# A change to a kernel

A Trainium2 kernel in raw Bass. Each change is traced through the code before it is run; then its result is given, and at the end why.

## The inputs

From the reference program:

~~~python
kernel_name = 'mk_macaron_d1_jaxref_r4_6227c6'
_drawn_inputs = setup_inputs
def setup_inputs(seed: int=0):
    np.random.seed(seed)
    _w = jnp.asarray
    def _L0_attn_setup():
        import jax, jax.numpy as jnp
        import numpy as np
        LAMBDA_0 = 1.0
        EPS = 1e-06
        key = jax.random.key(seed)
        ks = jax.random.split(key, 5)
        B, T, D, H = (4, 512, 256, 128)
        x = jax.random.normal(ks[0], (B, T, D), dtype=jnp.float32)
        Wq = jax.random.normal(ks[1], (H, D), dtype=jnp.float32) * D ** (-0.5)
        Wk = jax.random.normal(ks[2], (H, D), dtype=jnp.float32) * D ** (-0.5)
        Wv = jax.random.normal(ks[3], (H, D), dtype=jnp.float32) * D ** (-0.5)
        Wo = jax.random.normal(ks[4], (D, H), dtype=jnp.float32) * H ** (-0.5)
        bq = jnp.zeros((H,), jnp.float32)
        bk = jnp.zeros((H,), jnp.float32)
        bv = jnp.zeros((H,), jnp.float32)
        bo = jnp.zeros((D,), jnp.float32)
        return {'x': x, 'Wq': Wq, 'bq': bq, 'Wk': Wk, 'bk': bk, 'Wv': Wv, 'bv': bv, 'Wo': Wo, 'bo': bo}
    _L0_attn_in = _L0_attn_setup()
    def _L0_ffn_setup():
        import jax, jax.numpy as jnp
        import numpy as np
        EMB = 256
        FF = 4 * EMB
        def _ternary(w):
            scale = jnp.maximum(jnp.mean(jnp.abs(w)), 1e-08)
            w_t = jnp.clip(jnp.round(w / scale), -1.0, 1.0)
            return w + jax.lax.stop_gradient(w_t - w)
        key = jax.random.key(seed)
        kx, k1, k2, kb1, kb2 = jax.random.split(key, 5)
        x = jax.random.normal(kx, (4, 512, EMB), dtype=jnp.float32)
        lim1 = 1.0 / np.sqrt(EMB)
        lim2 = 1.0 / np.sqrt(FF)
        W1 = jax.random.uniform(k1, (FF, EMB), jnp.float32, -lim1, lim1)
        b1 = jax.random.uniform(kb1, (FF,), jnp.float32, -lim1, lim1)
        W2 = jax.random.uniform(k2, (EMB, FF), jnp.float32, -lim2, lim2)
        b2 = jax.random.uniform(kb2, (EMB,), jnp.float32, -lim2, lim2)
        return {'x': x, 'W1': W1, 'b1': b1, 'W2': W2, 'b2': b2}
    _L0_ffn_in = _L0_ffn_setup()
    _d = {'L0_attn_x': _L0_attn_in['x'], 'L0_attn_Wq': _L0_attn_in['Wq'], 'L0_attn_bq': _L0_attn_in['bq'], 'L0_attn_Wk': _L0_attn_in['Wk'], 'L0_attn_bk': _L0_attn_in['bk'], 'L0_attn_Wv': _L0_attn_in['Wv'], 'L0_attn_bv': _L0_attn_in['bv'], 'L0_attn_Wo': _L0_attn_in['Wo'], 'L0_attn_bo': _L0_attn_in['bo'], 'L0_ffn_W1': _L0_ffn_in['W1'], 'L0_ffn_b1': _L0_ffn_in['b1'], 'L0_ffn_W2': _L0_ffn_in['W2'], 'L0_ffn_b2': _L0_ffn_in['b2']}
    _x0 = _d['L0_attn_x']
    _d['L0_attn_x'] = jax.random.normal(jax.random.fold_in(jax.random.key(seed), 1), (8, 1024, 256), dtype=_x0.dtype)
    del _x0
    return _d
def setup_inputs(seed=0):
    import zlib
    import numpy as np
    out = dict(_drawn_inputs(seed))
    spreads = {'L0_attn_bq': (0.0, 0.1),
     'L0_attn_bk': (0.0, 0.1),
     'L0_attn_bv': (0.0, 0.1),
     'L0_attn_bo': (0.0, 2.0)}
    factors = {'L0_ffn_b1': 8.0, 'L0_ffn_b2': 200.0}
    for name, (base, spread) in spreads.items():
        noise = np.random.default_rng([zlib.crc32(name.encode()), seed]).standard_normal(out[name].shape)
        drawn = base * np.exp(spread * noise) if base else spread * noise
        out[name] = jnp.asarray(drawn.astype(out[name].dtype))
    for name, factor in factors.items():
        out[name] = (out[name] * factor).astype(out[name].dtype)
    return out
~~~

## The kernel

This version passes the check below. Parts that the changes do not touch are left out, as marked.

~~~python
from contextlib import ExitStack
import concourse.bass as bass
from concourse import mybir
F32 = mybir.dt.float32
F16 = mybir.dt.float16
ALU = mybir.AluOpType
ACT = mybir.ActivationFunctionType
AX_X = mybir.AxisListType.X
P = 128
BATCH, T, D = 8, 1024, 256
H = 128
FF = 1024
# ... lines 13 to 19 left out
NP = BATCH * CHUNKS
# ... lines 21 to 26 left out
W = 32
# ... lines 28 to 38 left out
def steps(eng, count, body, head=3, tail=1):
# ... lines 40 to 50 left out
def constants(nc, ctx, c):
    def sb(name, shape, dt=F32):
        return ctx.enter_context(nc.sbuf_tensor(name, shape, dt))
    c.w1 = sb("w1_ternary", [P, DC, FF], F16)
    c.w2 = sb("w2_ternary", [P, FC, D], F16)
    c.b1 = sb("b1_columns", [P, FC])
    c.hb2 = sb("half_b2_rows", [P, D])
    c.ident = sb("ident", [P, P])
    c.ident16 = sb("ident16", [P, P], F16)
# ... lines 60 to 65 left out
class Preparation:
    def __init__(self, nc, ctx, a, c, ps):
        def tmp(name, shape, dt=F32):
            return ctx.enter_context(nc.sbuf_tensor(name, shape, dt))
        def sem(name):
            return ctx.enter_context(nc.semaphore(name))
# ... lines 72 to 81 left out
        self.ps = ps
        self.w_in = [sem("prep_w1_in"), sem("prep_w2_in")]
        self.small_in = sem("prep_small_in")
        self.abs_done = sem("prep_abs_done")
        self.dve = sem("prep_dve_chain")
        self.links = 0
# ... lines 88 to 96 stand in the diff
                     ).then_inc(self.w_in[i], 16)
    def load_small(self, sp):
        sp.dma_start(self.c.b1[:], self.a["b1"]).then_inc(self.small_in, 16)
        sp.dma_start(self.b2_rows[:], self.a["b2"].partition_broadcast(P)).then_inc(self.small_in, 16)
    def absolute(self, act):
        nc = self.nc
        for i in range(2):
            act.wait_ge(self.w_in[i], 16)
            for half in (slice(0, 1024), slice(1024, 2048)):
# ... lines 106 to 112 left out
    def sums(self, v, i):
        nc = self.nc
        for h in range(2):
            v.wait_ge(self.abs_done, 2 * i + h + 1)
            ins = nc.vector.tensor_reduce(
                self.part[:, i, 16 * h:16 * h + 16],
                self.absw[:, i, 1024 * h:1024 * h + 1024].rearrange("p (a b) -> p a b", b=64), AX_X, ALU.add)
# ... lines 120 to 126 stand in the diff
    def threshold(self, v, i):
        nc, thr = self.nc, self.thr
        v.wait_ge(self.mean_done, i + 1)
        self.link(v, nc.vector.tensor_scalar(thr[:, 0, i:i + 1], self.ps[i], 1e-8, 0.5, ALU.max, ALU.mult))
        self.link(v, nc.vector.tensor_scalar(thr[:, 1, i:i + 1], thr[:, 0, i:i + 1], -1.0, None, ALU.mult))
    def compare(self, v, i):
        self.link(v, self.nc.vector.tensor_scalar(self.below[:, i], self.raw[i][:], self.thr[:, 1, i:i + 1], None,
                                                  ALU.is_lt))
    def ternary(self, v, i):
# ... lines 136 to 142 stand in the diff
        nc.gpsimd.memset(c.eps[:], LN_EPS)
        nc.gpsimd.memset(c.plus_half[:], 0.5)
        nc.gpsimd.memset(self.mean_w[:], 1.0 / (FF * D))
        nc.gpsimd.memset(c.ident[:], 0.0)
        nc.gpsimd.memset(c.causal[:], 1.0).then_inc(self.pool, 1)
        pool.wait_ge(self.pool, 1)
        nc.gpsimd.affine_select(out=c.ident[:], in_=c.ident[:], compare_op=ALU.not_equal, fill=1.0,
                                base=0, pattern=[[1, P]], channel_multiplier=-1)
# ... lines 151 to 169 stand in the diff
    with ExitStack() as ctx:
        def sb(what, shape, dt=F32):
            return ctx.enter_context(nc.sbuf_tensor(f"{name}_{what}", shape, dt))
        def psum(what, shape, dt=F32):
            return ctx.enter_context(nc.psum_tensor(f"{name}_{what}", shape, dt))
        def sem(what):
            return ctx.enter_context(nc.semaphore(f"{name}_{what}"))
# ... lines 177 to 211 left out
        prep = Preparation(nc, ctx, a, c, [y[:, 0:1] for y in ps_y]) if a is not None else None
# ... lines 213 to 216 left out
        with nc.Block() as block:
            @block.sync
            def _(sp):
# ... lines 220 to 235 left out
            def _(v):
# ... lines 237 to 310 left out
            def _(pool):
                def rsqrt(st):
                    pool.wait_ge(stats_done, st.n + 1)
                    nc.gpsimd.tensor_tensor(ve[:], mv[:, :, 1], c.eps[:], ALU.add).then_inc(ve_done, 1)
# ... lines 315 to 321 left out
                def add_bias(st):
                    pool.wait_ge(x_in[st.s], 16 * (st.pair + 1))
                    wait(pool, xo_done, BT * (st.n - 1)) if not is_first(st) else None
                    nc.gpsimd.tensor_tensor(xb[st.s][:], x[st.s][:],
                                            c.hb2[:].unsqueeze(1).to_broadcast([P, BT, D]),
                                            ALU.add).then_inc(xb_done, 1)
# ... lines 328 to 337 left out
                if prep:
                    pool.wait_ge(xl_done, 1)
                    prep.leaf_constants(pool)
                    pool.wait_ge(prep.hb2_done, 1)
# ... lines 342 to 344 left out
            def _(act):
# ... lines 346 to 349 left out
                def gelu(st, f):
# ... lines 351 to 354 left out
                    nc.scalar.activation(ps_h[f % 4][:], ps_h[f % 4][:], ACT.Gelu,
                                         bias=c.b1[:, f:f + 1]).then_inc(g_done, 1)
# ... lines 357 to 376 left out
            def _(pe):
                def turn(st):
# ... lines 379 to 381 left out
                    for i, part in enumerate((xh, xl)):
                        for d in range(DC):
                            for t in range(BT):
                                ins = nc.tensor.transpose(ps_t[i][:, d, t * P:(t + 1) * P],
                                                          part[:, t, d * P:(d + 1) * P], c.ident16[:])
# ... lines 387 to 398 left out
                    ins.then_inc(h_done, 1)
                def second_product(st, t, half):
# ... lines 401 to 407 stand in the diff
                        for part in (hh, hl):
                            ins = nc.tensor.matmul(ps_y[t % 2][:], part[st.s][:, f, t * P:(t + 1) * P], c.w2[:, f],
# ... lines 410 to 412 left out
                def step(st):
                    first, last, prev = is_first(st), is_last(st, NBLOCK), st.later(-1)
                    for f in range(FC):
# ... lines 416 to 418 left out
                        if f == 5 and not last:
                            turn(st.later(1))
                    if not first:
                        second_product(prev, BT - 1, 1)
                if prep:
                    prep.mean(pe, 0)
# ... lines 425 to 431 stand in the diff
                        second_product(Step((NBLOCK - 1) // 2, (NBLOCK - 1) % 2), t, half)
def keys(nc, x1, m, c, a):
    x_v = x1.rearrange("(n c t) d -> n t c d", c=HC, t=P)
    uT_v = m.uT.rearrange("(c b) i j -> b i c j", b=BATCH)
    with ExitStack() as ctx:
        def sb(what, shape, dt=F32):
            return ctx.enter_context(nc.sbuf_tensor(f"keys_{what}", shape, dt))
        def psum(what, shape, dt=F32):
            return ctx.enter_context(nc.psum_tensor(f"keys_{what}", shape, dt))
        def sem(what):
            return ctx.enter_context(nc.semaphore(f"keys_{what}"))
# ... lines 443 to 493 left out
        with nc.Block() as block:
            @block.sync
            def _(sp):
# ... lines 497 to 520 left out
            def _(v):
# ... lines 522 to 547 left out
                def add_eps(st):
# ... lines 549 to 551 left out
                    nc.vector.tensor_scalar(m.knorm[:, bass.ds(st.n * HC, HC)], norm[:], NORM_EPS, None,
                                            ALU.add).then_inc(norm_eps_done, 1)
# ... lines 554 to 557 left out
                def prefix(st, j):
# ... lines 559 to 567 left out
                    nc.vector.tensor_tensor(m.KK[:, bass.ds(st.pair + (chunk + 1) * BATCH, 1), :],
                                            ps_p[st.s][:, j:j + 1], m.KK[:, bass.ds(st.pair + chunk * BATCH, 1), :],
                                            ALU.add).then_inc(kk_done, 1)
# ... lines 571 to 591 left out
            def _(pool):
                def rsqrt(st):
                    pool.wait_ge(stats_done, st.n + 1)
                    nc.gpsimd.tensor_tensor(ve[:], mv[:, :, 1], c.eps[:], ALU.add).then_inc(ve_done, 1)
# ... lines 596 to 608 left out
            def _(act):
# ... lines 610 to 641 left out
            def _(pe):
                def turn_a(st):
                    pe.wait_ge(xn_done, st.n + 1)
                    wait(pe, aT_done, 2 * st.n)
                    for j in range(HC):
                        for d in range(DC):
                            i = nc.tensor.transpose(ps_a[:, j, d], xn[:, j, d * P:(d + 1) * P], c.ident[:])
# ... lines 649 to 658 left out
                def turn_u(st):
                    wait(pe, uT_done, st.n)
                    for j in range(HC):
                        i = nc.tensor.transpose(ps_u[:, j], u[st.s][:, j], c.ident[:])
# ... lines 663 to 670 left out
                def step(st):
                    stage(st, -3, squares)
                    stage(st, -3, turn_u)
                    stage(st, 0, turn_a)
# ... lines 675 to 682 stand in the diff
    assert NSTEP == 16
# ... lines 684 to 690 stand in the diff
                                 "columns": [(COLUMNS, 0, 64)]}[end]]
QV_MAX = 6
BANKS = 4
def groups_of(w):
    n = 512 // w
    return n, NP // n
# ... lines 697 to 707 stand in the diff
        self.start, self.users = [], []
        for kind, _, w in plan:
            self.start.append(len(self.users))
            self.users += bank_users(kind, w)
    def emptied(self, n, engine):
        return self.users[:n].count(engine)
def y_fill(g):
    return max(2 * g - 1, 0)
def s_fill(g, count):
    return min(2 * g + 2, 2 * count - 1)
def factorise(nc, name, end, m, c, a=None):
    first_time = a is not None
    plan = make_plan(end, first_time)
    fills = Fills(plan)
    with ExitStack() as ctx:
        def sb(what, shape, dt=F32):
            return ctx.enter_context(nc.sbuf_tensor(f"{name}_{what}", shape, dt))
        def psum(what, shape, dt=F32):
            return ctx.enter_context(nc.psum_tensor(f"{name}_{what}", shape, dt))
        def sem(what):
            return ctx.enter_context(nc.semaphore(f"{name}_{what}"))
        KK, Tn, Tt, dinv, ndinv = m.KK, m.Tn, m.Tt, m.dinv, m.ndinv
        prod = sb("rank_one", [P, RW, W])
        mult = [sb(f"multipliers{i}", [P, W]) for i in range(2)]
        dl = sb("lane_dinv", [P, W])
        Y = [sb(f"Y{i}", [P, 512]) for i in range(2)]
# ... lines 734 to 745 left out
        YV = {w: sb(f"Yd_and_V{w}", [P, NP, w]) for w in (32, 64)}
        ps_lane = psum("ps_lane", [P, 2, 512])
        M = ps_lane[:].rearrange("p a (b x) -> p (a b) x", x=2 * W)
        ps = [psum(f"ps{i}", [P, 512]) for i in range(BANKS)]
# ... lines 750 to 754 left out
        chain = sem("lane_chain")
        leaf_done = sem("leaf_done")
        filled = sem("bank_filled")
# ... lines 758 to 763 stand in the diff
            ones_done = sem("ones_done")
            a_in = [sem(f"aT_in{s}") for s in range(2)]
            u_in = [sem(f"uT_in{s}") for s in range(2)]
# ... lines 767 to 773 left out
            v_stored = [sem(f"v_stored{s}") for s in range(2)]
        def span(o, w):
            return slice(o, o + w)
# ... lines 777 to 783 stand in the diff
                def load(n):
                    s = n % 2
# ... lines 786 to 812 left out
            def _(pool):
                def clear():
                    for i in range(NW - 1):
                        rows, cols = span(i * W, W), slice((i + 1) * W, P)
                        nc.gpsimd.memset(Tn[rows, :, cols], 0.0).then_inc(zeros, 1)
                        pool.wait_ge(zeros, 2 * i + 1)
                        rows, cols = span((i + 1) * W, W), slice(0, (i + 1) * W)
                        nc.gpsimd.memset(Tt[rows, :, cols], 0.0).then_inc(zeros, 1)
                        pool.wait_ge(zeros, 2 * i + 2)
                def qv(index, n, slot):
                    s = n % 2
                    pool.wait_ge(v_copied, n + 1)
                    if n > 1:
                        pool.wait_ge(v_stored[s], 16 * (n // 2))
                    nc.gpsimd.tensor_tensor(v_out[s][:], v_raw[s][:], bv[:].unsqueeze(1).to_broadcast([P, HC, H]),
                                            ALU.add).then_inc(v_done, 1)
                    pool.wait_ge(q_done, n + 1)
                    pool.wait_ge(u_in[s], 16 * (n // 2 + 1))
# ... lines 831 to 845 stand in the diff
                def note(ins):
                    links[0] += 1
                    ins.then_inc(chain, 1)
                    return links[0]
                def leaf(index, o):
                    r = leaf_number(o)
                    R = c.R[r % 2]
                    def multipliers(j):
                        for h in range(2):
                            lanes = slice(h * NP, (h + 1) * NP)
                            shape = [NP, W - 1 - j]
                            i = nc.vector.scalar_tensor_tensor(
                                out=mult[j % 2][lanes, j + 1 - h:W - h], in0=R[lanes, j, j + 1:W], scalar=-1.0,
                                in1=dl[lanes, j:j + 1].to_broadcast(shape), op0=ALU.mult, op1=ALU.mult)
                        return note(i)
                    v.wait_ge(leaf_in, r + 1)
                    v.wait_ge(act_emptied, fills.emptied(fills.start[index] + 1, "act"))
# ... lines 863 to 869 left out
                    for j in range(W - 1):
# ... lines 871 to 884 left out
                        if n:
                            v.wait_ge(chain, links[0])
                            i = nc.vector.tensor_tensor(prod[:, :n],
                                                        mult[j % 2][:, 2 * r0::2].unsqueeze(2).to_broadcast(shape),
                                                        R[:, j:j + 1, window].to_broadcast(shape), ALU.mult)
# ... lines 890 to 896 left out
                        if n:
                            v.wait_ge(chain, product)
                            note(nc.vector.tensor_tensor(M[:, r0:r0 + 1, window], M[:, r0:r0 + 1, window],
                                                         prod[:, :1], ALU.add))
                        v.wait_ge(chain, inverse)
                        scaled = multipliers(j + 1)
                        if n > 1:
                            note(nc.vector.tensor_tensor(M[:, r0 + 1:, window], M[:, r0 + 1:, window],
                                                         prod[:, 1:n], ALU.add))
                def leaf_out(index, o):
                    n = fills.start[index] + 4
                    v.wait_ge(filled, n + 1)
                    nc.vector.tensor_copy(dinv[span(o, W)], ps[n % BANKS][0:W, 0:NP])
# ... lines 910 to 922 stand in the diff
                        fill = fills.start[index] + s_fill(g, count)
                        v.wait_ge(filled, fill + 1)
                        nc.vector.tensor_tensor(KK[b2, pr, b2],
                                                ps[fill % BANKS][b2].rearrange("i (p j) -> i p j", p=n),
                                                KK[b2, pr, b2], ALU.add).then_inc(dve_emptied, 1)
                    v.wait_ge(dve_emptied, fills.emptied(fills.start[index], "dve"))
                    scale(0)
                    for g in range(count):
                        if g + 1 < count:
                            scale(g + 1)
                        update(g)
                for index, (kind, o, w) in enumerate(plan):
                    if kind == LEAF_IN:
                        leaf(index, o)
                    elif kind == LEAF_OUT:
                        leaf_out(index, o)
                    elif kind == SCHUR:
                        schur(index, o, w)
            @block.scalar
            def _(act):
                def empty(fill, dst, src):
                    act.wait_ge(filled, fill + 1)
                    nc.scalar.activation(dst, src, ACT.Copy).then_inc(act_emptied, 1)
                def reset_lanes():
                    nc.scalar.activation(M[:, :, W:], c.lane_ident[:], ACT.Copy).then_inc(lane_reset, 1)
                def leaf_in_(fill):
                    empty(fill, M[NP:, :, 0:W], ps[fill % BANKS][0:NP].rearrange("p (r x) -> p r x", x=W))
                def leaf_out(first, o):
                    for q in range(4):
                        fill, at = first + q, o + 8 * q
                        empty(fill, Tt[span(o, W), :, at:at + 8],
                              ps[fill % BANKS][0:W].rearrange("j (i p) -> j p i", i=8))
# ... lines 955 to 957 left out
                def turn_n(first, o):
                    for q in range(4):
                        fill, at = first + q, o + 8 * q
# ... lines 961 to 969 stand in the diff
                    if n > 1:
                        act.wait_ge(q_stored[s], 16 * (n // 2))
                        act.wait_ge(uq_done, n - 1)
                    nc.scalar.activation(qT[s][:], ps_q[:], ACT.Identity, bias=bq[:, 0:1]).then_inc(q_done, 1)
                    act.wait_ge(v_made, n + 1)
                    if n > 1:
                        act.wait_ge(v_done, n - 1)
                    nc.scalar.activation(v_raw[s][:], ps_v[:], ACT.Copy).then_inc(v_copied, 1)
                def block_out(first, w, at, dst):
                    n, count = groups_of(w)
                    for g in range(count):
                        fill = first + g
                        empty(fill, dst(slice(g * n, g * n + n)),
                              ps[fill % BANKS][at].rearrange("i (p j) -> i p j", p=n))
# ... lines 984 to 986 left out
                for index, (kind, o, w) in enumerate(plan):
                    first, b1, b2 = fills.start[index], span(o, w), span(o + w, w)
                    if kind == LEAF_IN:
                        leaf_in_(first)
                    elif kind == QV:
                        for i in range(w):
                            qv(o + i)
                    elif kind == DOTS:
                        empty(first, m.uq[:, o * HC:(o + w) * HC], ps[first % BANKS][:, :w * HC])
                    elif kind == LEAF_OUT:
                        leaf_out(first, o)
                    elif kind == TURN_N:
# ... lines 999 to 1004 stand in the diff
                        block_out(first, w, b2, lambda pr: Tn[b2, pr, b1])
                    else:
                        block_out(first, w, b1, lambda pr: Tt[b1, pr, b2])
            @block.tensor
            def _(pe):
                def free(fill):
                    last = fill - BANKS
                    if last >= 0:
                        user = fills.users[last]
                        pe.wait_ge(act_emptied if user == "act" else dve_emptied,
                                   fills.emptied(last + 1, user))
                    return ps[fill % BANKS]
                def all_emptied(first):
                    wait(pe, act_emptied, fills.emptied(first, "act"))
                    wait(pe, dve_emptied, fills.emptied(first, "dve"))
                def leaf_in_(first, o):
                    b = span(o, W)
                    pe.wait_ge(lane_reset, leaf_number(o) + 1)
                    to = free(first)
                    for j in range(RW):
                        i = nc.tensor.transpose(to[0:NP, j * W:(j + 1) * W], KK[b, :, o + 2 * j + 1], c.ident[b, b])
                    i.then_inc(filled, 1)
                    for j in range(RW):
                        i = nc.tensor.transpose(M[0:NP, j, 0:W], KK[b, :, o + 2 * j], c.ident[b, b])
                    i.then_inc(leaf_in, 1)
                def turn(fill, source, final=None):
                    to = free(fill)
                    for k in range(8):
                        if final:
                            pe.wait_ge(row_done, final(k))
                        i = nc.tensor.transpose(to[0:W, k * NP:(k + 1) * NP], source(k), c.ident[0:NP, 0:NP])
                    i.then_inc(filled, 1)
                def leaf_out(first, o):
                    r = leaf_number(o)
                    for q in range(4):
                        turn(first + q, lambda k: c.R[r % 2][0:NP, 8 * q + k, W:],
                             final=lambda k: W * r + 8 * q + k + 1)
                    to = free(first + 4)
                    pe.wait_ge(leaf_done, r + 1)
                    nc.tensor.transpose(to[0:W, 0:NP], dl[0:NP], c.ident[0:NP, 0:NP]).then_inc(filled, 1)
# ... lines 1045 to 1073 stand in the diff
                    pe.wait_ge(a_in[s], 16 * (n // 2 + 1))
                    if n:
                        pe.wait_ge(q_done, n)
                    for d in range(DC):
                        i = nc.tensor.matmul(ps_q[:], wqv[:, d, 0], aT[s][:, :, d], start=(d == 0), stop=(d == DC - 1))
                    i.then_inc(q_made, 1)
                    if n:
                        pe.wait_ge(v_copied, n)
                    for j in range(HC):
                        for d in range(DC):
                            i = nc.tensor.matmul(ps_v[:, j], aT[s][:, j, d], wqv[:, d, 1],
                                                 start=(d == 0), stop=(d == DC - 1))
                    i.then_inc(v_made, 1)
                def dots(first, o, w):
                    to = free(first)
                    pe.wait_ge(uq_done, o + w)
                    for k in range(w):
                        for j in range(HC):
                            at = k * HC + j
                            i = nc.tensor.matmul(to[:, at:at + 1], uq[:, k, j], ones[:], start=True, stop=True)
                    i.then_inc(filled, 1)
                def products(first, w, at, left, right):
                    n, count = groups_of(w)
                    all_emptied(first)
                    for g in range(count):
                        to = free(first + g)
                        for k in range(n):
                            p = g * n + k
                            i = nc.tensor.matmul(to[at, k * w:(k + 1) * w], left(p), right(p), start=True, stop=True)
                        i.then_inc(filled, 1)
# ... lines 1104 to 1106 left out
                for index, (kind, o, w) in enumerate(plan):
                    first, b1, b2 = fills.start[index], span(o, w), span(o + w, w)
                    if first_time and (kind, w) == (SCHUR, 2 * W):
                        pe.wait_ge(zeros, 2 * (NW - 1))
                    if kind == LEAF_IN:
                        all_emptied(first)
                        leaf_in_(first, o)
                    elif kind == QV:
                        for i in range(w):
                            qv(o + i)
                    elif kind == DOTS:
                        dots(first, o, w)
                    elif kind == LEAF_OUT:
                        leaf_out(first, o)
                    elif kind == TURN_N:
# ... lines 1122 to 1127 stand in the diff
                        products(first, w, b2, lambda p: Tt[b2, p, b2], lambda p: YV[w][b2, p])
                    else:
                        products(first, w, b1, lambda p: YV[w][b2, p], lambda p: Tt[b2, p, b2])
def gram(nc, m, c):
    uT_v, UA_v = (y.rearrange("(g k) i j -> g i k j", k=GROUP) for y in (m.uT, m.UA))
    with ExitStack() as ctx:
        def sb(what, shape, dt=F32):
            return ctx.enter_context(nc.sbuf_tensor(f"gram_{what}", shape, dt))
        def psum(what):
            return [ctx.enter_context(nc.psum_tensor(f"gram_{what}{i}", [P, GROUP, P], F32)) for i in range(2)]
        def sem(what):
            return ctx.enter_context(nc.semaphore(f"gram_{what}"))
# ... lines 1140 to 1149 left out
        with nc.Block() as block:
            @block.sync
            def _(sp):
# ... lines 1153 to 1168 left out
            def _(v):
                def scale(st):
                    if not is_first(st):
                        wait(v, a_done, st.n - 1)
                    nc.vector.tensor_tensor(Td[st.s][:], m.Tn[:, bass.ds(st.n * GROUP, GROUP), :],
                                            m.dinv[:, bass.ds(st.n * GROUP, GROUP)].unsqueeze(2).to_broadcast(group),
                                            ALU.mult).then_inc(td_done, 1)
# ... lines 1176 to 1181 left out
                def add_identity(st):
                    v.wait_ge(g_done, st.n + 1)
                    nc.vector.tensor_tensor(m.KK[:, bass.ds(st.n * GROUP, GROUP), :], ps_g[st.s][:],
                                            c.ident[:].unsqueeze(1).to_broadcast(group),
                                            ALU.add).then_inc(kk_done, 1)
# ... lines 1187 to 1197 left out
            def _(act):
# ... lines 1199 to 1223 left out
            def _(pe):
# ... lines 1225 to 1261 left out
def outputs(nc, x1, x2, m, c, a):
    x_v, o_v = (y.rearrange("(b c t) d -> c t b d", b=BATCH, t=P) for y in (x1, x2))
    UA_v, qT_v, v_v = (y.rearrange("(g k) i j -> g i k j", k=GROUP) for y in (m.UA, m.qT, m.v))
    with ExitStack() as ctx:
        def sb(what, shape, dt=F32):
            return ctx.enter_context(nc.sbuf_tensor(f"out_{what}", shape, dt))
        def psum(what, shape):
            return ctx.enter_context(nc.psum_tensor(f"out_{what}", shape, F32))
        def sem(what):
            return ctx.enter_context(nc.semaphore(f"out_{what}"))
# ... lines 1272 to 1291 left out
        with nc.Block() as block:
            @block.sync
            def _(sp):
# ... lines 1295 to 1316 left out
            def _(pool):
                def scale_v(st):
# ... lines 1319 to 1322 left out
                    nc.gpsimd.tensor_tensor(vd[st.s][:], v0[st.s][:], dcol[st.s][:].unsqueeze(2).to_broadcast(group),
                                            ALU.mult).then_inc(vd_done, 1)
                def add_bias(st):
# ... lines 1326 to 1328 left out
                    nc.gpsimd.tensor_tensor(xb[st.s][:], x[st.s][:], bo[:].unsqueeze(1).to_broadcast(wide),
                                            ALU.add).then_inc(xb_done, 1)
# ... lines 1331 to 1338 left out
            def _(v):
# ... lines 1340 to 1344 left out
                def mask(st):
# ... lines 1346 to 1348 left out
                    nc.vector.tensor_tensor(sc[st.s][:], ps_s[:], c.causal[:].unsqueeze(1).to_broadcast(group),
                                            ALU.mult).then_inc(sc_done, 1)
                def update(st):
                    v.wait_ge(m_done, st.n + 1)
                    nc.vector.tensor_tensor(M[st.s][:], ps_m[:], M[st.s][:], ALU.add).then_inc(M_done, 1)
                def residual(st):
# ... lines 1355 to 1357 left out
                    nc.vector.tensor_tensor(xo[st.s][:], ps_r[:], xb[st.s][:], ALU.add).then_inc(xo_done, 1)
# ... lines 1359 to 1365 left out
                nc.vector.tensor_tensor(s_all[:], m.knorm[:], m.uq[:], ALU.mult).then_inc(s_done_all, 1)
                v.wait_ge(s_done_all, 1)
                nc.vector.tensor_tensor(s_over_d[:].rearrange("p (c b) -> p b c", b=BATCH),
                                        s_all[:].rearrange("p (b c) -> p b c", b=BATCH),
                                        m.dinv[:].rearrange("p (c b) -> p b c", b=BATCH),
                                        ALU.mult).then_inc(s_done_all, 1)
# ... lines 1372 to 1379 left out
            def _(act):
# ... lines 1381 to 1402 left out
            def _(pe):
# ... lines 1404 to 1458 left out
def macaron(nc, a, out):
    def dram(name, shape):
        return nc.dram_tensor(name, shape, F32, kind="Internal").ap()
# ... lines 1462 to 1465 left out
    with ExitStack() as ctx:
# ... lines 1467 to 1469 left out
        with ExitStack() as own:
            m.KK, m.Tn, m.Tt = (own.enter_context(nc.sbuf_tensor(n, [P, NP, P], F32)) for n in ("KK", "Tn", "Tt"))
            m.dinv, m.ndinv = (own.enter_context(nc.sbuf_tensor(n, [P, NP], F32)) for n in ("dinv", "minus_dinv"))
# ... lines 1473 to 1505 left out
~~~

## The check

Each version is built for the chip and then run in the instruction-level simulator with its race detector on. The run must end, and the outputs must be finite and agree with the reference within bounds. A version can fail by a data race, a semaphore race, a deadlock, NaN or inf, wrong values, a read of memory that it has not written, or a refusal by the build. The simulator fills memory that was never written with NaN and refuses most reads of bytes that still belong to an earlier tile. The race detector takes semaphore waits and drains, with what follows from them, as order. Queue order serves between TensorE's matmuls and transposes, except in the row-tile case below; on another engine it does not order a compute instruction's write after an earlier compute instruction's read, whatever the distance. It also counts as data races, when nothing orders them, two engines on one PSUM bank and 32-partition quadrant, reads included; two matmuls from different row tiles of one tiling mode into one bank and quadrant; and two Pool instructions in which different Q7 cores both read or both write the same 16 partitions, the cores being counted from each operand's start partition. A wait on an engine's compute instruction covers its earlier compute instructions. Most reads of SBUF or PSUM bytes last written under another tensor's name are refused, padding included.

## Change 1, to the kernel above

~~~diff
--- before.py
+++ after.py
@@ -88,9 +88,8 @@
         self.sums_done = sem("prep_sums_done")
         self.mean_done = sem("prep_mean_done")
         self.pool = sem("prep_pool_chain")
-        self.consts_done = sem("prep_constants_done")
         self.hb2_done = sem("prep_half_b2_done")
-        self.ready = [sem("prep_w1_ready"), sem("prep_w2_ready")]
+        self.ready = sem("prep_weights_ready")
     def load(self, sp, i):
         view = self.a["W2T" if i else "W1T"].rearrange("(c p) f -> p c f", p=P)
         sp.dma_start(self.raw[i][:].rearrange("p (c f) -> p c f", c=FC if i else DC), view
@@ -120,7 +119,7 @@
         self.link(v, ins)
         nc.vector.tensor_reduce(self.colsum[:, i:i + 1], self.part[:, i], AX_X, ALU.add).then_inc(self.sums_done, 1)
     def mean(self, pe, i):
-        pe.wait_ge(self.consts_done, 1)
+        pe.wait_ge(self.pool, 3)
         pe.wait_ge(self.sums_done, i + 1)
         self.nc.tensor.matmul(self.ps[i], self.mean_w[:], self.colsum[:, i:i + 1], start=True, stop=True
                               ).then_inc(self.mean_done, 1)
@@ -136,7 +135,7 @@
         nc, thr = self.nc, self.thr
         nc.vector.scalar_tensor_tensor(out=self.tern[i], in0=self.raw[i][:], scalar=thr[:, 0, i:i + 1],
                                        in1=self.below[:, i], op0=ALU.is_gt, op1=ALU.subtract
-                                       ).then_inc(self.ready[i], 1)
+                                       ).then_inc(self.ready, 1)
     def constants(self, pool):
         nc, c = self.nc, self.c
         nc.gpsimd.memset(c.minus_half[:], -0.5)
@@ -151,19 +150,19 @@
         nc.gpsimd.affine_select(out=c.causal[:], in_=c.causal[:], compare_op=ALU.is_ge, fill=0.0,
                                 base=0, pattern=[[1, P]], channel_multiplier=-1).then_inc(self.pool, 1)
         pool.wait_ge(self.pool, 2)
-        nc.gpsimd.tensor_copy(c.ident16[:], c.ident[:]).then_inc(self.consts_done, 1)
-        pool.wait_ge(self.consts_done, 1)
+        nc.gpsimd.tensor_copy(c.ident16[:], c.ident[:]).then_inc(self.pool, 1)
+        pool.wait_ge(self.pool, 3)
     def leaf_constants(self, pool):
         nc, c = self.nc, self.c
         nc.gpsimd.memset(c.lane_ident[:], 0.0)
         for i in range(2):
             nc.gpsimd.memset(c.R[i][:], 0.0).then_inc(self.pool, 1)
-        pool.wait_ge(self.pool, 4)
+        pool.wait_ge(self.pool, 5)
         for h in range(2):
             half = c.lane_ident[h * NP:(h + 1) * NP]
             nc.gpsimd.affine_select(out=half, in_=half, compare_op=ALU.not_equal, fill=1.0, base=h,
                                     pattern=[[2, RW], [-1, W]], channel_multiplier=0).then_inc(self.pool, 1)
-        pool.wait_ge(self.pool, 6)
+        pool.wait_ge(self.pool, 7)
 def feed_forward(nc, name, src, dst, c, a=None):
     x_v = src.rearrange("(n p t) d -> n p t d", p=P, t=BT)
     o_v = dst.rearrange("(n p t) d -> n p t d", p=P, t=BT)
@@ -401,7 +400,7 @@
                     if t == 0 and half == 0:
                         pe.wait_ge(hl_done, FC * (st.n + 1))
                         if prep and is_first(st):
-                            pe.wait_ge(prep.ready[1], 1)
+                            pe.wait_ge(prep.ready, 2)
                     if half == 0 and not (is_first(st) and t < 2):
                         pe.wait_ge(xo_done, BT * st.n + t - 1)
                     for f in range(half * FC // 2, (half + 1) * FC // 2):
@@ -425,7 +424,7 @@
                 turn(Step(0, 0))
                 if prep:
                     prep.mean(pe, 1)
-                    pe.wait_ge(prep.ready[0], 1)
+                    pe.wait_ge(prep.ready, 1)
                 run(pe, step)
                 for t in range(BT):
                     for half in range(2):
@@ -675,8 +674,8 @@
                     stage(st, -1, product)
                 pe.wait_ge(w_in, 32)
                 run(pe, step)
-LEAF_IN, LEAF_OUT, TURN_N, SCHUR, FIRST, ROWS, COLUMNS, QV, DOTS = (
-    "leaf in", "leaf out", "turn n", "schur", "first", "rows", "columns", "qv", "dots")
+LEAF_IN, LEAF_OUT, TURN_N, SCHUR, FAR, FIRST, ROWS, COLUMNS, QV, DOTS = (
+    "leaf in", "leaf out", "turn n", "schur", "far", "first", "rows", "columns", "qv", "dots")
 def make_plan(end, with_qv):
     def qv(first, count):
         return [(QV, first, count), (DOTS, first, count)] if with_qv else []
@@ -684,7 +683,8 @@
     return [(LEAF_IN, 0, 32), *qv(0, 6), (LEAF_OUT, 0, 32), (SCHUR, 0, 32),
             (LEAF_IN, 32, 32), (TURN_N, 0, 32), (FIRST, 0, 32), *qv(6, 4), (LEAF_OUT, 32, 32),
             (COLUMNS, 0, 32), (SCHUR, 0, 64),
-            (LEAF_IN, 64, 32), (TURN_N, 32, 32), (ROWS, 0, 32), (FIRST, 0, 64), *qv(10, 2), (LEAF_OUT, 64, 32),
+            (LEAF_IN, 64, 32), (FAR, 0, 64), (TURN_N, 32, 32), (ROWS, 0, 32), (FIRST, 0, 64), *qv(10, 2),
+            (LEAF_OUT, 64, 32),
             (SCHUR, 64, 32),
             (LEAF_IN, 96, 32), (TURN_N, 64, 32), (FIRST, 64, 32), *qv(12, 4), (LEAF_OUT, 96, 32),
             (COLUMNS, 64, 32), *{"rows": [(TURN_N, 96, 32), (ROWS, 64, 32), (ROWS, 0, 64)],
@@ -697,11 +697,12 @@
 def bank_users(kind, w):
     if kind in (QV, DOTS):
         return ["act"] * (kind == DOTS)
-    count = groups_of(w)[1]
     if kind == LEAF_OUT:
         return ["act"] * 4 + ["dve"]
-    if kind == SCHUR:
-        return ["act"] + ["act", "dve"] * (count - 1) + ["dve"]
+    if kind in (SCHUR, FAR):
+        y, s = "act", "dve" if kind == SCHUR else "act"
+        return [y] + [y, s] * (groups_of(W)[1] - 1) + [s]
+    count = groups_of(w)[1]
     return ["act"] * {LEAF_IN: 1, TURN_N: 4}.get(kind, count)
 class Fills:
     def __init__(self, plan):
@@ -758,6 +759,8 @@
         act_emptied = sem("act_emptied")
         dve_emptied = sem("dve_emptied")
         yd_done = sem("yd_done")
+        far_yd_done = sem("far_yd_done")
+        far_done = sem("far_done")
         if first_time:
             zeros = sem("zeros")
             w_in = sem("wqv_in")
@@ -777,7 +780,7 @@
         def leaf_number(o):
             return o // W
         def yds_before(index):
-            return sum(groups_of(w)[1] for kind, _, w in plan[:index] if kind == SCHUR)
+            return sum(groups_of(W)[1] for kind, _, _ in plan[:index] if kind == SCHUR)
         with nc.Block() as block:
             @block.sync
             def _(sp):
@@ -831,15 +834,35 @@
                     if slot == 0 and n:
                         pool.wait_ge(filled, fills.start[index])
                     nc.gpsimd.tensor_tensor(uq[:, slot], uT[s][:], qT[s][:], ALU.mult).then_inc(uq_done, 1)
+                def far(first, w):
+                    n, count = groups_of(W)
+                    b1, b2, cols = span(0, w), span(w, w), span(w + W, W)
+                    def scale(g):
+                        pr = slice(g * n, g * n + n)
+                        pool.wait_ge(act_emptied, fills.emptied(first + y_fill(g) + 1, "act"))
+                        nc.gpsimd.tensor_tensor(YV[w][b1, pr, W:], Y[g % 2][b1].rearrange("i (p j) -> i p j", p=n),
+                                                ndinv[b1, pr].unsqueeze(2).to_broadcast([w, n, W]),
+                                                ALU.mult).then_inc(far_yd_done, 1)
+                    scale(0)
+                    for g in range(count):
+                        if g + 1 < count:
+                            scale(g + 1)
+                        pr = slice(g * n, g * n + n)
+                        pool.wait_ge(act_emptied, fills.emptied(first + s_fill(g, count) + 1, "act"))
+                        nc.gpsimd.tensor_tensor(KK[b2, pr, cols], Y[g % 2][b2].rearrange("i (p j) -> i p j", p=n),
+                                                KK[b2, pr, cols], ALU.add).then_inc(far_done, 1)
+                    pool.wait_ge(far_done, count)
                 if first_time:
                     nc.gpsimd.memset(ones[:], 1.0).then_inc(ones_done, 1)
                     pool.wait_ge(w_in, 64)
-                    for index, (kind, o, w) in enumerate(plan):
-                        if kind == QV:
-                            for i in range(w):
-                                qv(index, o + i, i)
-                            if o == 0:
-                                clear()
+                for index, (kind, o, w) in enumerate(plan):
+                    if kind == QV:
+                        for i in range(w):
+                            qv(index, o + i, i)
+                        if o == 0:
+                            clear()
+                    elif kind == FAR:
+                        far(fills.start[index], w)
             @block.vector
             def _(v):
                 links = [0]
@@ -910,13 +933,13 @@
                     nc.vector.tensor_scalar(ndinv[span(o, W)], ps[n % BANKS][0:W, 0:NP], -1.0, None,
                                             ALU.mult).then_inc(dve_emptied, 1)
                 def schur(index, o, w):
-                    n, count = groups_of(w)
-                    b1, b2 = span(o, w), span(o + w, w)
+                    n, count = groups_of(W)
+                    b1, b2 = span(o, w), span(o + w, W)
                     def scale(g):
                         pr = slice(g * n, g * n + n)
                         v.wait_ge(act_emptied, fills.emptied(fills.start[index] + y_fill(g) + 1, "act"))
-                        nc.vector.tensor_tensor(YV[w][b1, pr], Y[g % 2][b1].rearrange("i (p j) -> i p j", p=n),
-                                                ndinv[b1, pr].unsqueeze(2).to_broadcast([w, n, w]),
+                        nc.vector.tensor_tensor(YV[w][b1, pr, 0:W], Y[g % 2][b1].rearrange("i (p j) -> i p j", p=n),
+                                                ndinv[b1, pr].unsqueeze(2).to_broadcast([w, n, W]),
                                                 ALU.mult).then_inc(yd_done, 1)
                     def update(g):
                         pr = slice(g * n, g * n + n)
@@ -961,9 +984,22 @@
                         empty(fill, Tn[span(o, W), :, at:at + 8],
                               ps[fill % BANKS][0:W].rearrange("i (j p) -> i p j", j=8))
                 def schur(first, o, w):
-                    for g in range(groups_of(w)[1]):
+                    for g in range(groups_of(W)[1]):
                         fill = first + y_fill(g)
                         empty(fill, Y[g % 2][span(o, w)], ps[fill % BANKS][span(o, w)])
+                def far(first, w):
+                    count = groups_of(W)[1]
+                    def copy_y(g):
+                        fill = first + y_fill(g)
+                        empty(fill, Y[g % 2][0:w], ps[fill % BANKS][0:w])
+                    copy_y(0)
+                    for g in range(count):
+                        if g + 1 < count:
+                            copy_y(g + 1)
+                        fill = first + s_fill(g, count)
+                        if g > 1:
+                            act.wait_ge(far_done, g - 1)
+                        empty(fill, Y[g % 2][w:], ps[fill % BANKS][w:])
                 def qv(n):
                     s = n % 2
                     act.wait_ge(q_made, n + 1)
@@ -999,6 +1035,8 @@
                         turn_n(first, o)
                     elif kind == SCHUR:
                         schur(first, o, w)
+                    elif kind == FAR:
+                        far(first, w)
                     elif kind == FIRST:
                         block_out(first, w, b2, lambda pr: YV[w][b2, pr])
                     elif kind == ROWS:
@@ -1045,29 +1083,46 @@
                 def turn_n(first, o):
                     for q in range(4):
                         turn(first + q, lambda k: c.R[leaf_number(o) % 2][0:NP, :, W + 8 * q + k])
+                def reduce_right(first, g, b1, cols):
+                    n = groups_of(W)[0]
+                    to = free(first + y_fill(g))
+                    for k in range(n):
+                        p = g * n + k
+                        i = nc.tensor.matmul(to[b1, k * W:(k + 1) * W], Tt[b1, p, b1], KK[b1, p, cols],
+                                             start=True, stop=True)
+                    i.then_inc(filled, 1)
                 def schur(index, first, o, w):
-                    n, count = groups_of(w)
-                    b1, b2 = span(o, w), span(o + w, w)
-                    def reduce_right(g):
-                        fill = first + y_fill(g)
-                        to = free(fill)
-                        for k in range(n):
-                            p = g * n + k
-                            i = nc.tensor.matmul(to[b1, k * w:(k + 1) * w], Tt[b1, p, b1], KK[b1, p, b2],
-                                                 start=True, stop=True)
-                        i.then_inc(filled, 1)
+                    n, count = groups_of(W)
+                    b1, b2 = span(o, w), span(o + w, W)
                     all_emptied(first)
-                    reduce_right(0)
+                    if o:
+                        pe.wait_ge(far_done, count)
+                    reduce_right(first, 0, b1, b2)
                     for g in range(count):
                         if g + 1 < count:
-                            reduce_right(g + 1)
+                            reduce_right(first, g + 1, b1, b2)
                         pe.wait_ge(act_emptied, fills.emptied(first + y_fill(g) + 1, "act"))
                         pe.wait_ge(yd_done, yds_before(index) + g + 1)
                         fill = first + s_fill(g, count)
                         to = free(fill)
                         for k in range(n):
-                            i = nc.tensor.matmul(to[b2, k * w:(k + 1) * w], Y[g % 2][b1, k * w:(k + 1) * w],
-                                                 YV[w][b1, g * n + k], start=True, stop=True)
+                            i = nc.tensor.matmul(to[b2, k * W:(k + 1) * W], Y[g % 2][b1, k * W:(k + 1) * W],
+                                                 YV[w][b1, g * n + k, 0:W], start=True, stop=True)
+                        i.then_inc(filled, 1)
+                def far(first, w):
+                    n, count = groups_of(W)
+                    b1, b2, cols = span(0, w), span(w, w), span(w + W, W)
+                    all_emptied(first)
+                    reduce_right(first, 0, b1, cols)
+                    for g in range(count):
+                        if g + 1 < count:
+                            reduce_right(first, g + 1, b1, cols)
+                        pe.wait_ge(far_yd_done, g + 1)
+                        fill = first + s_fill(g, count)
+                        to = free(fill)
+                        for k in range(n):
+                            i = nc.tensor.matmul(to[b2, k * W:(k + 1) * W], YV[w][b1, g * n + k],
+                                                 Y[g % 2][b1, k * W:(k + 1) * W], start=True, stop=True)
                         i.then_inc(filled, 1)
                 def qv(n):
                     s = n % 2
@@ -1122,6 +1177,8 @@
                         turn_n(first, o)
                     elif kind == SCHUR:
                         schur(index, first, o, w)
+                    elif kind == FAR:
+                        far(first, w)
                     elif kind == FIRST:
                         products(first, w, b2, lambda p: YV[w][b1, p], lambda p: Tn[b1, p, b1])
                     elif kind == ROWS:
~~~

### Trace

1. Hunks in order.
- Preparation: `consts_done` is folded into `pool` (counts 3, 5, 7); `ready[0]` and `ready[1]` become one `ready` (waits 1, 2).
- Plan: `(FAR, 0, 64)` follows `(LEAF_IN, 64, 32)`; `bank_users` gives SCHUR and FAR `2*groups_of(W)[1]` fills.
- New semaphores `far_yd_done` and `far_done`; `yds_before` counts with `W`.
- Pool `far`: reads `Y`, `ndinv`, `KK`, writes `YV[64][0:64, pr, 32:]` and `KK[64:128, pr, 96:128]`; the plan loop leaves `if first_time`.
- Vector `schur`: width `W`, `b2 = span(o + w, W)`.
- Scalar `schur` and `far`: copies from `ps` into `Y`.
- TensorE `reduce_right`, `schur` with a wait on `far_done`, and `far`.

2. Sizes. `M` has 16 rows of `2 * W`, and `M[NP:]` is its upper half of lanes; the two halves `h * NP` of `lane_ident` over 128 partitions give NP = 64. `groups_of(32)` is n = 16, count = 4. FAR takes 8 fills, all "act": y at 0, 1, 3, 5 and s at 2, 4, 6, 7. TensorE and Scalar both issue y0, y1, s0, y2, s1, y3, s2, s3, which is fill order 0 to 7.

3. Semaphore `pool`. The increments are the `causal` memset (1), the second `affine_select` (2) and the `ident16` copy (3), then `pool.wait_ge(self.pool, 3)`. Can a `leaf_constants` increment supply 3? Pool waits for 1, 2 and 3 before issuing those, so only the copy meets it. The `R` memsets give 4 and 5, the selects 6 and 7, matching the new waits. Other users of `consts_done` would stand in omitted lines and are not guessed at.

4. Semaphore `ready`. Both increments come from `ternary` on VectorE, whose queue the Trainium skill, "PSUM — Partial Sum Buffer", describes as strict FIFO. Could the second increment land unordered with `pe.wait_ge(prep.ready, 1)`? Each value has one source on one engine, provided `ternary(v, 0)` is issued first. That order lies in omitted lines 237 to 310.

5. `pe.wait_ge(far_done, count)` under `if o:`. The SCHUR steps are (0,32), (0,64) and (64,32); only the last has o nonzero, and it follows FAR. Four increments occur per `factorise`, so 4 is reached. It orders Pool's `KK` writes before the read of `KK[64:96, p, 96:128]` and, through `filled`, before Vector's update of `KK[96:128, pr, 96:128]`.

6. Arithmetic. SCHUR (0,64) now updates `KK[64:96, p, 64:96]` and leaves the scaled left half in `YV[64][0:64, p, 0:32]`. FAR fills columns 32:64 with −d·Yright. Its matmul has `YV[64][0:64, p]` (64 columns) as stationary operand and Yright as moving operand, giving rows 64:128 of −[Yl Yr]ᵀ·d·Yr, added to columns 96:128. Only `KK[96:128, p, 64:96]` goes without an update. The printed readers are diagonal blocks (`leaf_in_`) and the upper block (`KK[b1, p, cols]`), so it is not read there. `FIRST (0,64)` follows FAR and finds both halves of `YV[64]` written.

7. Operands. Pool touches SBUF only. Its `scale` has output and both inputs at partition 0; its add has all three at partition 64, so cores line up within each instruction. Across instructions, `scale` uses partitions 0:64 and the add 64:128, which are disjoint. Matmul outputs are 16 × 32 = 512 columns, one bank. `Y[g % 2][w:]` is written by Scalar before Pool's first read, behind `act_emptied` at `s_fill + 1`.

8. PSUM banks in FAR. y and s matmuls both take operands from partitions 0:64, one row tile, and `free(fill)` waits for the emptying of fill − 4. `all_emptied(first)` covers the preceding LEAF_IN fill. The concurrent Vector `leaf` works on `ps_lane`, a separate tensor. No bank is shared by two engines without a wait between them.

9. Entry to FAR. Does Scalar's `copy_y(0)` overwrite `Y[0][0:64]` while SCHUR still reads it? TensorE's reads precede the `filled` increment that `empty` waits on. Vector's `scale` reads are covered by `yd_done`, which TensorE waited on before its s matmuls. Pool's reads of `ndinv` follow `all_emptied`, then `filled`, then `act_emptied`.

10. Reuse of `Y[g % 2][0:64]` inside FAR. `copy_y(2)` is fill 3 and waits for `filled` ≥ first + 4. TensorE issued s0 (fill 2) earlier, behind `far_yd_done` ≥ 1, so Pool's `scale(0)` read is complete. `copy_y(3)`, fill 5, follows s1 and `far_yd_done` ≥ 2 in the same way.

11. Reuse of `Y[g % 2][64:]`. For g = 2, `act.wait_ge(far_done, 1)` covers the add of g = 0; for g = 3 the value 2 covers g = 1. These slots are guarded. A cycle check: Pool's add 0 needs Scalar's fill 2 only, and `scale(2)` needs fill 3, which needs nothing later from Pool.

12. After FAR. Pool's adds for g = 2, 3 read `Y[0][64:]`, `Y[1][64:]`. The next writer there is Scalar `schur` (64,32), which writes `Y[g % 2][64:96]` behind `filled`, behind TensorE's `far_done` ≥ 4. That wait closes it.

13. `FIRST (0,64)`. Scalar writes `YV[64][64:128]`, disjoint from FAR's partitions. TensorE reads `YV[64][0:64]` after its own wait for `far_yd_done` ≥ 4. Its groups are still `groups_of(64)`, 8 fills, and `bank_users` returns count 8 for it.

14. `KK` against the leaf. `leaf_in_(first, 64)` reads `KK[64:96, :, 64:96]`, disjoint from columns 96:128 and complete before FAR's fills. FAR's `reduce_right` reads `KK[0:64, p, 96:128]`. SCHUR (0,32) updates only `KK[32:64, :, 32:64]`, and `Tt[0:64, p, 0:64]` carries the inverse factor of the whole 64-block, as it did for the old 64-wide read. The zero fill of `Tt` was waited on at `(SCHUR, 2 * W)`, which precedes FAR.

15. Vector `update` for SCHUR (0,64): `b2` is 64:96, `ps[...][b2]` rearranged with p = 16 gives [32, 16, 32], matching `KK[b2, pr, b2]`. The s matmul takes `Y[g % 2][0:64, 32 columns]`, so M = 32 at partition 64. `yds_before` gives 0, 4, 8, with four increments per step.

16. Pool's neighbours. In the first pass the order is qv 6 to 9, `far`, qv 10. Their buffers are disjoint from FAR's. The wait `filled` ≥ `fills.start[index]` uses recomputed starts, and `uq_done` for DOTS comes after `far` ends, which depends on earlier fills alone. Consecutive adds write disjoint `pr` ranges. No waits were removed with the moved loop.

17. Weighing. No printed line shows a certain fault. The riskiest new access is Scalar's later write to `Y[g % 2][64:96]` against Pool's last reads, closed by `pe.wait_ge(far_done, count)`. The residual risks are the merged `ready` wait, whose order sits in omitted lines, and the two extra semaphores. The forecast is a pass.

Verdict before the run: it passes the check (chance of passing: 72 in 100).

### Result

The version passed the check.

## Why change 1 passed

A near version failed with a data race:

~~~text
RaceCondition: Serialization hazard (Pool instruction with Q7 core 0 reading SBUF partitions 64-79 then Pool instruction with Q7 core 4 reading SBUF partitions 64-79): the earlier instruction is Pool instruction #166 and engine Pool is only synchronized with Pool instructions through #164 when the current instruction issues; two Q7 cores both reading, or both writing, the same 16 SBUF partitions at the same time can corrupt data and hang the Pool engine (seen on trn2 hardware). Make the Pool engine wait for the earlier instruction's completion before it issues the current one.
Earlier instruction:
[cut]
~~~

From that version to this one (the hunks that bear on the fault; 7 others are left out):

~~~diff
--- before.py
+++ after.py
@@ -853,4 +852,5 @@
                         nc.gpsimd.tensor_tensor(KK[b2, pr, cols], Y[g % 2][b2].rearrange("i (p j) -> i p j", p=n),
                                                 KK[b2, pr, cols], ALU.add).then_inc(far_done, 1)
+                    pool.wait_ge(far_done, count)
                 if first_time:
                     nc.gpsimd.memset(ones[:], 1.0).then_inc(ones_done, 1)
~~~

The exposed place is the end of Pool's `far`. Its add, `nc.gpsimd.tensor_tensor(KK[b2, pr, cols], Y[g % 2][b2]..., KK[b2, pr, cols], ALU.add)`, has `b2 = span(64, 64)`, so its operands start at partition 64. Q7 cores are counted from the operand's start partition, so core 0 reads partitions 64-79.

The next Pool instruction in the first pass belongs to `qv(10, 2)`: the add into `v_out[s][:]` with shape `[P, HC, H]` starts at partition 0, where core 4 reads 64-79.

The rule comes from the message: two cores both reading, or both writing, the same 16 partitions must be ordered, whichever tensors they touch. The Trainium skill, "GPSIMD Engine Reference", says consecutive Pool instructions are no barrier between cores.

`pool.wait_ge(far_done, count)`, with count = 4, holds Pool until the fourth add completes. The near version lacks that line. Its message names core 0, then core 4, on 64-79, with #166 earlier and Pool synchronized only through #164. The pair is likely a late add of `far` and that `qv` add; the message is cut and does not name them.

The passing kernel's `clear()` also uses offset start partitions and waits on `zeros` after every memset. The hazard is real on trn2; a chip run is not run.

The trace in hindsight. The forecast was right. It was reached without the deciding line: no step quotes `pool.wait_ge(far_done, count)`.

Step 16 closed Pool's neighbours on "Their buffers are disjoint from FAR's". That is true but no protection: core 0 of the add and core 4 of the next `qv` instruction both read partitions 64-79. Step 7 checked cores within `far` only. Step 17 therefore ranked Scalar's write to `Y[g % 2][64:96]` as riskiest.

Steps 2, 3 and 4 rested on left-out lines (the value of NP, other `consts_done` users, the `ternary` order). The pass settles these doubts and the two extra semaphores for build and simulator.

To carry over. When a new Pool instruction has operands that start at a partition other than 0, count its Q7 cores from that start and compare them with the Pool instructions before and after it. Where different cores both read or both write the same 16 partitions, look for a Pool wait on the earlier instruction's completion, even when the tensors differ.
